# A change to a kernel

A Trainium2 kernel in raw Bass. Each change is traced through the code before it is run; then its result is given, and at the end why.

## The inputs

From the reference program:

~~~python
kernel_name = 'mk_vit_tower_d1_tok_img768_r4_67b490'
~~~

The reference program's inputs, by name, type and shape:

~~~text
x: float32 [64, 3, 128, 128]
L0_tok_conv_w: float32 [192, 3, 16, 16]
L0_tok_conv_b: float32 [192]
L0_tok_wq: float32 [192, 192]
L0_tok_bq: float32 [192]
L0_tok_wk: float32 [192, 192]
L0_tok_bk: float32 [192]
L0_tok_wv: float32 [192, 192]
L0_tok_bv: float32 [192]
L0_tok_wo: float32 [192, 192]
L0_tok_bo: float32 [192]
L0_attn_ln_gamma: float32 [192]
L0_attn_ln_beta: float32 [192]
L0_attn_uv_W: float32 [192, 896]
L0_attn_uv_b: float32 [896]
L0_attn_gamma_qk: float32 [2, 128]
L0_attn_beta_qk: float32 [2, 128]
L0_attn_w_rel: float32 [255]
L0_attn_o_W: float32 [384, 192]
L0_attn_o_b: float32 [192]
L0_ffn_Wr: float32 [8, 192]
L0_ffn_W1: float32 [8, 768, 192]
L0_ffn_b1: float32 [8, 768]
L0_ffn_W2: float32 [8, 192, 768]
L0_ffn_b2: float32 [8, 192]
L0_ffn_sW1: float32 [768, 192]
L0_ffn_sb1: float32 [768]
L0_ffn_sW2: float32 [192, 768]
L0_ffn_sb2: float32 [192]
~~~

## The kernel

This version passes the check below. Parts that the changes do not touch are left out, as marked.

~~~python
import math
from contextlib import ExitStack
import concourse.bass as bass
from concourse import mybir
F32 = mybir.dt.float32
F32R = mybir.dt.float32r
I32 = mybir.dt.int32
U32 = mybir.dt.uint32
ALU = mybir.AluOpType
ACT = mybir.ActivationFunctionType
AX = mybir.AxisListType
P = 128
B, CH, IMG, PATCH = 64, 3, 128, 16
EMB, HEADS = 192, 12
L = (IMG // PATCH) ** 2
T = B * L
HD = EMB // HEADS
PAIRS = HEADS // 2
GT = 512
G = T // GT
SUB = GT // P
NT = T // P
KP = CH * PATCH * PATCH // P
# ... lines 24 to 26 left out
REST = 97
E_GAU, S_GAU = 384, 128
EC = E_GAU // P
NE, TOPK = 8, 2
HID = 4 * EMB
HK = HID // P
SLOT = 2 * P
SLOTS = (T * TOPK) // SLOT + NE - 1
ROW = EMB + 2
# ... lines 36 to 39 left out
HT, HS = GT // 2, SUB // 2
REGION = T
PIECE = REGION // G
BATCHES = ((0, NT - 2 * SUB), (NT - 2 * SUB, NT))
BT = NT - 2 * SUB
HALVES = 2 * G
HP = HK // 2
MIXED = 6
def declare(nc):
    shapes = dict(
        patches=[G, P, KP, GT], w_conv=[P, KP, EMB], b_conv=[P, 2], w_qkv=[P, 3, 3 * EMB],
        head_mask=[P, 2], w_o=[HC + 1, 2, EMB], w_uv=[P, 3, WUV], ln_gamma=[P, 3], ln_beta=[P, 2, REST],
        qk_gain=[P, 2, 2], qk_shift=[P, 2, 2], rope=[P, 2, L], rel_bias=[P, P], w_gau=[P, EC, EMB],
        b_gau=[1, EMB], w_route=[P, 2, NE], w1=[NE, P, 3, HID], w2=[P, NE, HK, EMB], b2=[1, NE * EMB],
        ws1=[P, 3, HID], ws2=[P, HK, EMB], bs2=[1, EMB], consts=[P, 2 * P + 2 * NE + SLOTS + 2],
    )
    d = {k: nc.dram_tensor(k, s, F32, kind="ExternalInput").ap() for k, s in shapes.items()}
    d["pad_rows"] = nc.dram_tensor("pad_rows", [PIECE, ROW], F32, kind="ExternalInput").ap()
    d["token_ids"] = nc.dram_tensor("token_ids", [P, NT], F32, kind="ExternalInput").ap()
    d["out"] = nc.dram_tensor("out", [T + SLOT, EMB], F32, kind="ExternalOutput").ap()
    d["x3t"] = nc.dram_tensor("x3t", [G, P, 2, GT], F32, kind="Internal").ap()
    d["h2"] = nc.dram_tensor("h2_of_groups", [G, P, SUB, EMB], F32, kind="Internal").ap()
    d["slot_rows"] = nc.dram_tensor("slot_rows", [NE * REGION + SLOT, ROW], F32, kind="Internal").ap()
# ... lines 63 to 68 left out
class Floor:
    def __init__(self, nc, at):
        self.nc, self.at = nc, at
    def __call__(self, name, shape, dt=F32):
        t = self.nc.alloc_sbuf_tensor_at(name, shape, dt, offset=self.at)
        self.at += -(-4 * math.prod(shape[1:]) // 32) * 32
        return t
def flat(t):
    return t[:].rearrange("p a b -> p (a b)") if len(t.shape) == 3 else t[:].rearrange("p a b c -> p (a b c)")
class Packed:
    def __init__(self, sb, name, cols):
# ... lines 80 to 82 left out
        self.rest = sb(name + "_rest", [REST, cols], F32R)
# ... lines 84 to 91 left out
def round_weights(act, w, raw, done):
    act.activation(w.hi[:], raw[0], ACT.Copy).then_inc(done, 1)
    act.activation(w.both[:], raw[1], ACT.Copy).then_inc(done, 1)
    act.activation(w.rest[:], raw[2][0:REST], ACT.Copy).then_inc(done, 1)
def rest_of_weights(dve, w, raw, rounded, done):
    dve.wait_ge(rounded, 1)
    dve.tensor_tensor(w.lo[:], raw[0], w.hi[:].bitcast(F32), ALU.subtract).then_inc(done, 1)
    dve.wait_ge(rounded, 3)
    dve.tensor_tensor(w.rest[0:TAIL], raw[2][0:TAIL], w.rest[0:TAIL].bitcast(F32), ALU.subtract).then_inc(done, 1)
    dve.tensor_tensor(w.rest[REST - 1:REST], raw[2][REST - 1:REST], w.rest[REST - 1:REST].bitcast(F32), ALU.subtract).then_inc(done, 1)
def build_program(nc, d):
    with ExitStack() as whole:
        psum = whole.enter_context(nc.psum_tensor("psum", [P, 8, 512], F32))
        tower(nc, d, whole, psum)
def tower(nc, d, scope, psum):
    def sem(name):
        return scope.enter_context(nc.semaphore(name))
    kept = Floor(nc, -(-nc.sbuf_base // 32) * 32)
    w2_flat = kept("w2_sb", [P, NT * ROW + KP * GT])
    w2 = w2_flat[:, 0:NE * HK * EMB].rearrange("p (e c n) -> p e c n", c=HK, n=EMB)
# ... lines 112 to 118 stand in the diff
    experts_iota = consts[:, 2 * P:2 * P + NE]
    region_starts = consts[:, 2 * P + NE:2 * P + 2 * NE]
    slot_starts = consts[:, 2 * P + 2 * NE:2 * P + 2 * NE + SLOTS + 1]
    not_bias_hi = consts[:, 2 * P + 2 * NE + SLOTS + 1:2 * P + 2 * NE + SLOTS + 2]
    b_conv = kept("b_conv_sb", [P, 2])
    head_mask = kept("head_mask_sb", [P, 2])
    gamma = kept("gamma_sb", [P, 3])
    qk_gain = kept("qk_gain_sb", [P, 2, 2])
    qk_shift = kept("qk_shift_sb", [P, 2, 2])
# ... lines 128 to 136 left out
    ones_at = kept.at
    rope = kept("rope_sb", [P, 2, L])
    conv_at = kept.at
# ... lines 140 to 143 left out
    qkv_at = kept.at
    w_qkv = Packed(kept, "w_qkv", 3 * EMB)
    tok = Packed(kept, "tok", GT)
    qk_at = kept.at
# ... lines 148 to 151 left out
    softmax_at = kept.at
# ... lines 153 to 157 left out
    att_end = kept.at
# ... lines 159 to 162 left out
    uv_end = kept.at
# ... lines 164 to 170 left out
    beta = h1_plus[:].rearrange("p s e -> p (s e)")[:, 0:2 * REST].rearrange("p (j r) -> p j r", r=REST)
# ... lines 172 to 180 left out
    h2 = kept("h2", [P, SUB, EMB])
    x3 = kept("x3", [P, SUB, EMB])
    x3_t = gated[:, 0:2]
    end_at = kept.at
    ones = Floor(nc, ones_at)("ones", [P, P])
    after_conv = Floor(nc, conv_at)
    ws1 = Packed(after_conv, "ws1", HID)
    xs_t = Packed(after_conv, "xs_t", HT)
    y_slot_at = after_conv.at
    x3_in = after_conv("x3_in", [P, 2, HT])
    out_rows = after_conv("out_rows", [P, 2, HS, EMB])
    y_slot = Floor(nc, y_slot_at)("y_slot", [P, 2, 2, EMB])
    assert after_conv.at <= qkv_at
    after_qkv = Floor(nc, qkv_at)
    h_t_at = after_qkv.at
    hs_hi = after_qkv("hs_hi", [P, HK, HT], F32R)
    hs_lo = after_qkv("hs_lo", [P, HK, HT], F32R)
    h_t = Floor(nc, h_t_at)("h_t", [P, 2, HK, SLOT])
    bs2 = after_qkv("bs2_sb", [P, EMB])
    rows_f = after_qkv("rows_f", [P, TOPK, NT])
    rows = after_qkv("rows", [P, TOPK, NT], U32)
    gate = after_qkv("gate", [P, 3, NT])
# ... lines 203 to 205 left out
    slot_expert = after_qkv("slot_expert", [1, SLOTS + 1], I32)
    slot_row_f = after_qkv("slot_row_f", [1, SLOTS + 1])
    slot_row = after_qkv("slot_row", [1, SLOTS + 1], I32)
    padded_i = after_qkv("padded_i", [1, NE], I32)
    padded = after_qkv("padded", [1, NE])
    ends = after_qkv("ends", [1, 2, NE])
    jump = after_qkv("jump", [1, NE])
    tokens = after_qkv("tokens", [P, 2], U32)
    assert after_qkv.at <= qk_at
# ... lines 215 to 221 stand in the diff
    mask = after_scores("mask", [P, BT, NE])
    place = after_scores("place", [P, BT, NE])
    x_slot = Floor(nc, x_slot_at)("x_slot", [P, 2, 2, ROW])
    top = after_scores("top", [P, TOPK, BT])
    at_expert = after_scores("at_expert", [P, BT])
    gap = after_scores("gap", [P, BT])
# ... lines 228 to 234 stand in the diff
    RANKS = 4
    PARTS = ((0, BT // 2), (BT // 2, BT), (BT, NT))
    def of_expert(e, i, n=P):
        return w1[0:n, 4 * HID * e + HID * i:4 * HID * e + HID * (i + 1)]
    def hs_bank(n):
        return (2, 3)[n % 2] if n < HP * MIXED else (2, 3, 6, 7)[n % 4]
    def ys_bank(m):
        return (0, 1)[m % 2] if m < HS * MIXED else (0, 1, 5)[m % 3]
    def before(bank, n):
        return max((m + 1 for m in range(n) if bank(m) == bank(n)), default=0)
# ... lines 245 to 251 left out
    pads_in, ws1_in, ws2_in, bs2_in = sem("pads_in"), sem("ws1_in"), sem("ws2_in"), sem("bs2_in")
# ... lines 253 to 267 left out
    probs_t_act, probs_t_dve = sem("probs_t_act"), sem("probs_t_dve")
    inv_ready, att_ready, att_t_ready, h1_ready = sem("inv_ready"), sem("att_ready"), sem("att_t_ready"), sem("h1_ready")
    stat_step, var1_ready, coef_step, coef1_ready = sem("stat_step"), sem("var1_ready"), sem("coef_step"), sem("coef1_ready")
    xn_ready, h1_plus_act, h1_plus_ready = sem("xn_ready"), sem("h1_plus_act"), sem("h1_plus_ready")
    tanh_ready, silu_ready = sem("tanh_ready"), sem("silu_ready")
    rope_1_ready, rope_2_half, rope_2_ready, rope_ready = sem("rope_1_ready"), sem("rope_2_half"), sem("rope_2_ready"), sem("rope_ready")
    biased_ready, kern_ready, gated_ready = sem("biased_ready"), sem("kern_ready"), sem("gated_ready")
    h2_ready, var2_ready, coef2_ready, x3_ready, x3_t_ready = sem("h2_ready"), sem("var2_ready"), sem("coef2_ready"), sem("x3_ready"), sem("x3_t_ready")
# ... lines 276 to 282 stand in the diff
    ones_ready, mask_ready, ranks_done, route_step = sem("ones_ready"), sem("mask_ready"), sem("ranks_done"), sem("route_step")
    ranks_read = sem("ranks_read")
    gates_ready = sem("gates_ready")
    gap_ready, gap_exp, table_ready = sem("gap_ready"), sem("gap_exp"), sem("table_ready")
    rows_ready, gate_set, base_set = sem("rows_ready"), sem("gate_set"), sem("base_set")
    sent = [[sem(f"sent{q}_{k}") for k in range(TOPK)] for q in range(len(PARTS))]
# ... lines 289 to 300 stand in the diff
    w_conv_raw = probs[:].rearrange("p s a h k -> p (s a h k)")[:, 0:KP * EMB].rearrange("p (c n) -> p c n", n=EMB)
    patch_weights = [(w_conv_raw, d["w_conv"]), (b_conv, d["b_conv"])]
    qkv_weights = [(t, d["w_qkv"][:, i]) for i, t in enumerate(qkv_raw)]
    weights = [(t, d["w_uv"][:, i]) for i, t in enumerate(uv_raw)]
    weights += [
        (head_mask, d["head_mask"]),
        (w_o, d["w_o"]), (gamma, d["ln_gamma"]), (beta, d["ln_beta"]),
        (qk_gain, d["qk_gain"]), (qk_shift, d["qk_shift"]), (rope, d["rope"]), (rel_bias, d["rel_bias"]),
        (w_gau, d["w_gau"]), (w_route, d["w_route"]), (consts, d["consts"]),
# ... lines 310 to 328 left out
    def v_dest(half, i):
        t = v_ones[64 * i:64 * i + 64, 2 * half:2 * half + 2, :, i, :]
        return t.rearrange("p s a (h e) -> p (s a) h e", e=VH)[:, :, :, 0:HD]
    def v_src(half, i):
        t = psum[64 * i:64 * i + 64, half, 0:2 * EMB]
# ... lines 334 to 347 left out
    def _(sp):
# ... lines 349 to 360 left out
        def store_h2(g):
            sp.wait_ge(h2_ready, 2 * g + 2)
            sp.dma_start(d["h2"][bass.ds(g, 1)].rearrange("a p s e -> p (a s) e"), h2[:]).then_inc(h2_kept, 16)
# ... lines 364 to 369 left out
        def fill_pads(g):
            regions = d["slot_rows"][0:NE * REGION, :].rearrange("(e p) w -> e p w", p=REGION)
            piece = regions[:, bass.ds(PIECE * g, PIECE), :].rearrange("e (a p) w -> a e (p w)", a=16)
            pads = d["pad_rows"].rearrange("(a p) w -> a (p w)", a=16).unsqueeze(1).broadcast_to([16, NE, PIECE // 16 * ROW])
# ... lines 374 to 388 left out
        fill_pads(G - 1)
        def load_x3(h):
            g, half = h // 2, h % 2
            sp.wait_ge(x3_t_kept, 32 * g + 32)
            t = slice(HT * half, HT * half + HT)
            for j, n in ((0, P), (1, TAIL)):
                sp.dma_start(x3_in[0:n, j, :], d["x3t"][g, 0:n, j, t]).then_inc(x3t_in, 16)
        def load_h2(h):
# ... lines 397 to 417 stand in the diff
        sp.wait_ge(patches_split, KP * G)
        for i, t in enumerate(ws1_raw):
            sp.dma_start(t, d["ws1"][:, i]).then_inc(ws1_in, 16)
        store_h2(G - 3)
        sp.wait_ge(chunk_done, KP * G)
        load_x3(0)
        load_h2(0)
# ... lines 425 to 438 stand in the diff
                sp.wait_ge(x_lo, 2 * h + 2)
                load_x3(h + 1)
# ... lines 441 to 449 stand in the diff
                sp.wait_ge(part[k], 16 * (b - a))
        sp.wait_ge(table_ready, 1)
        load(0, 0)
        load(1, 1)
        with sp.Fori(0, (SLOTS - 1) // 2) as i:
            sp.wait_ge(x_turned, 2 * i + 1)
            sp.wait_ge(meta_ready, 2 * i + 1)
            load(2 * i + 2, 0)
# ... lines 458 to 460 left out
        sp.wait_ge(out_stored, 16 * HALVES)
    @block.gpsimd
    def _(pool):
# ... lines 464 to 472 left out
        for n, (of, value) in enumerate(((slice(TAIL, REST), 0.0), (slice(TAIL, TAIL + 1), 1.0), (slice(REST - 1, REST), 1.0))):
# ... lines 474 to 523 left out
        def load_w2(experts):
            for e in experts:
                pool.dma_start(w2[:, e], d["w2"][:, e]).then_inc(w2_in, 16)
# ... lines 527 to 540 left out
        for n, (tile, value) in enumerate(((ones[:], 1.0), (x3_in[TAIL:REST, 1, :], 0.0), (x3_in[TAIL:TAIL + 1, 1, :], 1.0),
                                           (x3_in[REST - 1:REST, 1, :], 1.0))):
# ... lines 543 to 554 left out
        send(1, 0, 2)
        all_sent(0, 0)
        put_gates(0, 1)
        send(0, 1, 3)
        all_sent(1, 0)
        put_gates(1, 1)
        send(1, 1, 4)
        pool.wait_ge(x3_kept, 16 * G)
        pool.wait_ge(rows_ready, 2)
# ... lines 564 to 572 stand in the diff
        put_gates(2, 1)
        send(2, 1, 6)
# ... lines 575 to 581 stand in the diff
            apart(pool, pool_passed)
            pool.tensor_copy(meta[:, bass.ds(s, 1)].rearrange("p a j w -> p (a j) w"), x_slot[:, par, :, EMB:ROW]).then_inc(meta_ready, 1)
        def add_rows(s, par, half):
            take_meta(s + 1, 1 - par, half + par)
            pool.wait_ge(meta_ready, s + 1)
            least(pool, added, 32 * s)
            for j in range(2):
                apart(pool, pool_passed)
                pool.tensor_copy(tokens[:, j:j + 1], meta[:, bass.ds(s, 1), j, 1]).then_inc(tokens_ready, 1)
# ... lines 591 to 600 left out
    def _(act):
        def round_patches(g, chunks=(0, KP)):
            least(act, patches_in, 16 * g)
            for c in range(*chunks):
# ... lines 605 to 607 left out
                act.activation(patch_hi[:, c % RING, :], patches[:, c, :], ACT.Copy).then_inc(patches_rounded, 1)
# ... lines 609 to 617 left out
        def q_a_out(g):
            least(act, scores_done, SUB * g)
            act.wait_ge(qk_done, 3 * g + 1)
            for h in range(2):
                act.activation(q_a[:, :, h, :], images(psum[:, 2, :]), ACT.Copy, scale=head_mask[:, h:h + 1]).then_inc(qk_by_act, 1)
        def k_out(g):
            act.wait_ge(qk_done, 3 * g + 2)
            for a in range(2):
                act.activation(k_b[32 * a:32 * a + 32, a, :], psum[64 + 32 * a:96 + 32 * a, 3, :], ACT.Copy).then_inc(qk_by_act, 1)
            act.wait_ge(qk_done, 3 * g + 3)
            for a in range(2):
                act.activation(k_a[32 * a:32 * a + 32, a, :], psum[32 * a:32 * a + 32, 4, :], ACT.Copy).then_inc(qk_by_act, 1)
        def v_out(g, half):
            least(act, pv_done, SUB * g)
            act.wait_ge(v_done, 2 * g + half + 1)
            for i in range(2):
                act.activation(v_dest(half, i), v_src(half, i), ACT.Copy).then_inc(v_ready, 1)
# ... lines 635 to 638 left out
        def probs_t_out(g, s):
            act.wait_ge(probs_turned, SUB * g + s + 1)
            least(act, pv_done, SUB * g + s - 1)
            act.activation(probs_t[:, s % 2, 0:3, :], psum[:, score_banks(s), 0:384], ACT.Copy).then_inc(probs_t_act, 1)
        def att_t_out(g, s):
            act.wait_ge(att_turned, SUB * g + s + 1)
            least(act, proj_done, SUB * g + s - 1)
            act.activation(att_t[0:HC, s % 2, :, :].rearrange("p h (i q) -> p i h q", i=2),
                           psum[0:HC, 5, 0:2 * P].rearrange("p (i h q) -> p i h q", i=2, h=2), ACT.Copy)\
               .then_inc(att_t_ready, 1)
        def h1_out(g, s):
# ... lines 650 to 652 left out
            act.activation(h1[:, s, :], psum[:, 5, 2 * P:2 * P + EMB], ACT.Copy).then_inc(h1_ready, 1)
# ... lines 654 to 659 left out
        def xn_t_out(g, j):
            act.wait_ge(xn_turned, 2 * g + j + 1)
            least(act, uv_done, 9 * g)
            for part in ([xn_t.hi[:]] if j == 0 else [xn_t.both[0:TAIL], xn_t.rest[0:TAIL]]):
                act.activation(part, psum[0:part.shape[0], 6 + j, :], ACT.Copy).then_inc(xn_hi, 1)
# ... lines 665 to 670 left out
        def x3_t_out(g, j):
# ... lines 672 to 675 left out
            act.activation(x3_t[0:n, j, :], psum[0:n, 5, :], ACT.Copy).then_inc(x3_t_ready, 1)
        def x3_out(g):
# ... lines 678 to 680 left out
            for s in range(SUB):
                act.activation(x3[:, s, :], h2[:, s, :], ACT.Identity, scale=coef2[:, 1, s:s + 1],
# ... lines 683 to 760 left out
        def store_h2(g):
            act.wait_ge(h2_ready, 2 * g + 2)
            act.dma_start(d["h2"][g], h2[:]).then_inc(h2_kept, 16)
# ... lines 764 to 766 left out
        def store_x3_t(g):
            act.wait_ge(x3_t_ready, 2 * g + 2)
            for j, n in ((0, P), (1, TAIL)):
                act.dma_start(d["x3t"][g, 0:n, j, :], x3_t[0:n, j, :]).then_inc(x3_t_kept, 16)
        def shared_weights(i):
            act.wait_ge(ws1_in, 48)
            act.wait_ge(chunk_done, KP * G)
            tile, raw = ((ws1.hi[:], ws1_raw[0]), (ws1.both[:], ws1_raw[1]), (ws1.rest[:], ws1_raw[2][0:REST]))[i]
            act.activation(tile, raw, ACT.Copy).then_inc(shared_hi, 1)
# ... lines 776 to 782 stand in the diff
        def x_hi_out(h):
            act.wait_ge(x3t_in, 32 * (h + 1))
            least(act, hs_done, HP * h)
            act.activation(xs_t.hi[:], x3_in[:, 0, :], ACT.Copy).then_inc(x_hi, 1)
            for part in (xs_t.both[0:TAIL], xs_t.rest[0:TAIL]):
                act.activation(part, x3_in[0:TAIL, 1, :], ACT.Copy).then_inc(x_hi, 1)
        def hs_hi_out(h, pairs=range(HP)):
            least(act, ys_done, HS * h)
            act.wait_ge(v_done, 2 * G)
            for b in pairs:
# ... lines 793 to 800 stand in the diff
                act.wait_ge(route_done, 2 * G)
# ... lines 802 to 812 stand in the diff
            act.activation(gate[:, 2, a:b], gap[:, 0:b - a], ACT.Exp).then_inc(gap_exp, 1)
        def last(g):
            b = g - 1
            residual(b)
            exp(g, 2)
            att_t_out(g, 0)
            tanh_of(b, 5)
            h1_out(g, 0)
            shared_weights(0)
            att_t_out(g, 1)
            exp(g, 3)
            tanh_of(b, 6)
            h1_out(g, 1)
            shared_weights(1)
            probs_t_out(g, 2)
            tanh_of(b, 7)
            shared_weights(2)
            probs_t_out(g, 3)
# ... lines 831 to 836 stand in the diff
            hs_hi_out(0, (1,))
            att_t_out(g, 3)
# ... lines 839 to 845 stand in the diff
            hs_hi_out(1)
            x_hi_out(2)
            tanh_of(g, 0)
            store_h2(b)
            x3_out(b)
            store_x3(b)
            tanh_of(g, 1)
            x3_t_out(b, 0)
# ... lines 854 to 860 left out
            hs_hi_out(2, (2,))
            x_hi_out(3)
            residual(g)
            tanh_of(g, 5)
            tanh_of(g, 6)
            hs_hi_out(3, (0,))
            tanh_of(g, 7)
            hs_hi_out(3, (1,))
# ... lines 869 to 874 stand in the diff
            x3_out(g)
            store_x3(g)
            hs_hi_out(5, (0,))
            x3_t_out(g, 0)
            hs_hi_out(5, (1,))
            x3_t_out(g, 1)
# ... lines 881 to 896 stand in the diff
        act.wait_ge(const_ready, N_CONST)
        act.wait_ge(qkv_in, 48)
        round_weights(act, w_qkv, qkv_raw, qkv_hi)
        act.wait_ge(rows_set, 3)
        for t in (tok, xn_t):
            act.activation(t.rest[TAIL:REST], biased[TAIL:REST].rearrange("p s n -> p (s n)"), ACT.Copy).then_inc(rows_copied, 1)
        conv_out(0, 0)
        conv_out(0, 1)
# ... lines 905 to 915 left out
        def x_t_out(s):
            act.wait_ge(x_turned, s + 1)
            least(act, h_done, HK // 2 * s)
            act.activation(xs_t.hi[:], psum[:, RANKS, 0:SLOT], ACT.Copy).then_inc(x_t_hi, 1)
            for part in (xs_t.both[0:TAIL], xs_t.rest[0:TAIL]):
                act.activation(part, psum[0:TAIL, RANKS, SLOT:2 * SLOT], ACT.Copy).then_inc(x_t_hi, 1)
        def h_out(s, par, b):
            least(act, y_done, 2 * s - 2)
            act.wait_ge(h_done, HK // 2 * s + b + 1)
            act.activation(h_t[:, par, 2 * b:2 * b + 2, :].rearrange("p c t -> p (c t)"), h_pair(b), ACT.Relu).then_inc(h_by_act, 1)
        def y_out(s):
            act.wait_ge(meta_ready, s + 1)
            least(act, added, 32 * s)
            for j in range(2):
                act.wait_ge(y_plain_ready, 2 * s + j + 1)
                act.activation(y_slot[:, j, 1, :], y_slot[:, j, 0, :], ACT.Copy, scale=meta[:, bass.ds(s, 1), j, 0]).then_inc(y_ready, 1)
        def w1_out(s):
            e = act.value_load(slot_expert[0:1, bass.ds(s, 1)], min_val=0, max_val=NE - 1)
            least(act, h_done, HK // 2 * s)
            for now, i in ((ws1.hi, 0), (ws1.both, 2)):
                act.activation(now[:], w1[:, bass.ds(4 * HID * e + HID * i, HID)], ACT.Copy).then_inc(w1_by_act, 1)
        def step(s, par, half):
# ... lines 938 to 942 left out
        act.wait_ge(hs_done, HP * HALVES)
# ... lines 944 to 946 left out
        act.wait_ge(w1_lo, 2 * NE)
# ... lines 948 to 951 left out
        act.wait_ge(out_stored, 16 * HALVES)
# ... lines 953 to 955 left out
    def _(pe):
# ... lines 957 to 984 left out
        def v(g, half):
            for s in range(2):
                t = P * (2 * half + s)
                m = product(pe, psum[:, half, EMB * s:EMB * s + EMB], tok.activations(slice(t, t + P)),
# ... lines 989 to 1073 left out
        def gau(g, half, xn_count):
# ... lines 1075 to 1077 left out
            for s in (2 * half, 2 * half + 1):
                for c in range(EC):
                    m = mm(psum[:, 7 - half, EMB * (s % 2):EMB * (s % 2) + EMB], gated[:, c, P * s:P * s + P],
# ... lines 1081 to 1192 left out
        def hs(h, pairs=range(HP)):
            if h == 0 and 0 in pairs:
                pe.wait_ge(shared_hi, 3)
                pe.wait_ge(shared_lo, 2)
# ... lines 1197 to 1199 left out
            if h == MIXED:
# ... lines 1201 to 1210 left out
        def ys(h, subtiles=range(HS)):
            if h == 0 and 0 in subtiles:
                pe.wait_ge(shared_hi, 4)
                pe.wait_ge(shared_lo, 3)
                pe.wait_ge(probs_t_act, SUB * G)
                pe.wait_ge(probs_t_dve, SUB * G)
            for s in subtiles:
                m = HS * h + s
# ... lines 1219 to 1221 left out
                for c in range(HK):
                    if c % 2 == 0:
                        pe.wait_ge(hs_lo_ready, HP * h + c // 2 + 1)
                    for i, (h_part, w_part) in enumerate(((hs_hi, ws2_hi), (hs_hi, ws2_lo), (hs_lo, ws2_hi))):
                        mul = pe.matmul(psum[:, ys_bank(m), 0:EMB], h_part[:, c, P * s:P * s + P], w_part[:, c, :],
                                        start=(c == 0 and i == 0), stop=(c == HK - 1 and i == 2))
# ... lines 1228 to 1237 left out
        def last(g):
# ... lines 1239 to 1313 left out
            for h in range(MIXED, HALVES):
                hs(h)
                if h == MIXED:
# ... lines 1317 to 1331 left out
        for n in range(2):
            for j in range(2):
                k = TAIL if j else P
                m = mm(psum[0:REST, 6 + n, :], beta[0:k, j, :], uv_raw[j][0:k, 512 * n:512 * n + 512], j == 0, j == 1)
# ... lines 1336 to 1345 left out
        def turn_x(s, par, half):
            pe.wait_ge(x_slot_in[par], 16 * (half + 1))
# ... lines 1348 to 1352 left out
        def h(s):
# ... lines 1354 to 1357 left out
            for b in range(HK // 2):
# ... lines 1359 to 1363 left out
        def y(s, par, e):
            pe.wait_ge(h_by_act, 2 * s + 2)
            pe.wait_ge(h_by_dve, s + 1)
            for j in range(2):
                least(pe, y_plain_ready, 2 * s + j - 1)
                for c in range(HK):
                    m = pe.matmul(psum[:, j, 0:EMB], h_t[:, par, c, P * j:P * j + P],
                                  w2[:, bass.ds(e, 1), c, :].rearrange("p a n -> p (a n)"), start=(c == 0), stop=(c == HK - 1))
                m.then_inc(y_done, 1)
        def step(s, par, half):
            before = expert(s - 1)
            h(s)
            turn_x(s + 1, 1 - par, half + par)
# ... lines 1377 to 1381 left out
        pe.wait_ge(w2_in, 16 * NE)
        pe.wait_ge(table_ready, 1)
        pe.wait_ge(shared_ready, HS * HALVES)
# ... lines 1385 to 1387 left out
    def _(dve):
# ... lines 1389 to 1399 left out
        def fold_norm():
# ... lines 1401 to 1403 left out
            raw = uv_raw[2][0:REST].rearrange("p (a b) -> p a b", a=2)
            fold(dve.scalar_tensor_tensor(raw, raw, gamma[0:REST, 2:3], psum[0:REST, 6:8, :], ALU.mult, ALU.add), N_FOLDS)
        def split_patches(g, chunks=(0, KP)):
            for c in range(*chunks):
                dve.wait_ge(patches_rounded, KP * g + c + 1)
                dve.tensor_tensor(patch_lo[:, c % RING, :], patches[:, c, :], patch_hi[:, c % RING, :].bitcast(F32), ALU.subtract).then_inc(patches_split, 1)
        def tok_lo_out(g, j):
# ... lines 1411 to 1414 left out
            dve.scalar_tensor_tensor(lo, psum[0:n, j, :], b_conv[0:n, j:j + 1], hi.bitcast(F32), ALU.add, ALU.subtract).then_inc(tok_lo, 1)
        def xn_lo_out(g, j):
# ... lines 1417 to 1419 left out
            dve.tensor_tensor(lo, psum[0:hi.shape[0], 6 + j, :], hi.bitcast(F32), ALU.subtract).then_inc(xn_lo, 1)
# ... lines 1421 to 1428 left out
        def shift(g, s):
# ... lines 1430 to 1435 left out
            dve.tensor_tensor(probs[:, s % 2].rearrange("p a i k -> p i a k"), x, top.unsqueeze(3).broadcast_to([P, 2, PAIRS, L]), ALU.subtract)\
# ... lines 1437 to 1466 left out
        def xn_out(g):
            dve.wait_ge(coef1_ready, 2 * g + 2)
            least(dve, xn_turned, 2 * g)
            for s in range(SUB):
                dve.tensor_scalar(xn[:, s, :], h1[:, s, :], mean_var1[:, s, 0:1], coef[:, 7, s:s + 1],
                                  ALU.subtract, ALU.mult).then_inc(xn_ready, 1)
# ... lines 1473 to 1505 left out
        def h2_out(g, half):
            dve.wait_ge(gau_done, 2 * g + half + 1)
            dve.wait_ge(h1_plus_ready, g + 1)
            least(dve, h2_kept, 16 * g)
            s = slice(2 * half, 2 * half + 2)
            dve.tensor_tensor(h2[:, s, :], psum[:, 7 - half, 0:2 * EMB].rearrange("p (s e) -> p s e", e=EMB),
                              h1_plus[:, s, :], ALU.add).then_inc(h2_ready, 1)
        def moments2(g, stat_base):
            dve.wait_ge(h2_ready, 2 * g + 2)
            least(dve, coef2_ready, g)
            for s in range(SUB):
                dve.bn_stats(stats2[:, s, :], h2[:, s, :]).then_inc(stat_step, 1)
# ... lines 1518 to 1612 left out
        def pick(batch, k):
            a, b = BATCHES[batch]
            n = b - a
            logits, at = logits_all[:, a:b], at_expert[:, 0:n]
# ... lines 1617 to 1622 left out
            link(dve.tensor_reduce(at, place[:, 0:n], AX.X, ALU.min))
            link(dve.tensor_tensor(chosen[:, k, 0:n], by_token(experts_iota, n), by_expert(at, n), ALU.is_equal))
            if k == 0:
                link(dve.scalar_tensor_tensor(logits, chosen[:, 0, 0:n], -FAR, logits, ALU.mult, ALU.add))
            else:
                dve.tensor_tensor(gap[:, 0:n], top[:, 1, 0:n], top[:, 0, 0:n], ALU.subtract).then_inc(gap_ready, 1)
                dve.tensor_tensor(mask[:, 0:n], chosen[:, 0, 0:n], chosen[:, 1, 0:n], ALU.add).then_inc(mask_ready, 1)
        def read_ranks(batch):
# ... lines 1631 to 1636 left out
            link(dve.tensor_tensor(place[:, 0:n], ranks, running[:, 0, 0:n], ALU.subtract))
# ... lines 1638 to 1641 left out
        def prefix(batch):
            n = BATCHES[batch][1] - BATCHES[batch][0]
            at, hop = 0, 1
            while hop < n:
                link(dve.tensor_tensor(running[:, 1 - at, hop:n], running[:, at, hop:n], running[:, at, 0:n - hop], ALU.add))
                link(dve.tensor_copy(running[:, 1 - at, 0:hop], running[:, at, 0:hop]))
                at, hop = 1 - at, 2 * hop
            return at
        def place_rows(batch, at):
            a, b = BATCHES[batch]
            n = b - a
            link(dve.tensor_tensor(place[:, 0:n], place[:, 0:n], running[:, at, 0:n], ALU.add))
            link(dve.tensor_tensor(place[:, 0:n], place[:, 0:n], by_token(counts[:, batch, :], n), ALU.add))
            link(dve.tensor_tensor(counts[:, batch + 1, :], counts[:, batch, :], running[:, at, n - 1, :], ALU.add))
            for k in range(TOPK):
                link(dve.tensor_tensor(running[:, 1 - at, 0:n], chosen[:, k, 0:n], place[:, 0:n], ALU.mult))
                link(dve.tensor_reduce(rows_f[:, k, a:b], running[:, 1 - at, 0:n], AX.X, ALU.add))
# ... lines 1659 to 1665 left out
            dve.tensor_tensor(gate[:, 1, a:b], gate[:, 2, a:b], gate[:, 0, a:b], ALU.mult).then_inc(gates_ready, 1)
        def rest_lo(rest, raw):
            return dve.scalar_tensor_tensor(rest, rest.bitcast(F32), not_bias_hi[0:REST], raw, ALU.mult, ALU.add)
        def shared_weights(i):
            if i == 0:
                dve.wait_ge(shared_hi, 1)
                dve.tensor_tensor(ws1.lo[:], ws1_raw[0], ws1.hi[:].bitcast(F32), ALU.subtract).then_inc(shared_lo, 1)
            elif i == 1:
                dve.wait_ge(shared_hi, 3)
# ... lines 1675 to 1681 stand in the diff
        def x_lo_out(h):
            dve.wait_ge(x_hi, 3 * h + 3)
            least(dve, hs_done, HP * h)
            dve.tensor_tensor(xs_t.lo[:], x3_in[:, 0, :], xs_t.hi[:].bitcast(F32), ALU.subtract).then_inc(x_lo, 1)
            dve.tensor_tensor(xs_t.both[TAIL:P], x3_in[0:TAIL, 1, :], xs_t.both[0:TAIL].bitcast(F32), ALU.subtract).then_inc(x_lo, 1)
        def hs_lo_out(h, pairs=range(HP)):
            least(dve, ys_done, HS * h)
            for b in pairs:
                n, cols = HP * h + b, slice(SLOT * 2 * b, SLOT * 2 * (b + 1))
                dve.wait_ge(hs_hi_ready, n + 1)
                dve.scalar_tensor_tensor(flat(hs_lo)[:, cols], psum[:, hs_bank(n), :], 0.0, flat(hs_hi)[:, cols].bitcast(F32), ALU.max, ALU.subtract)\
# ... lines 1693 to 1699 stand in the diff
            for s in subtiles:
                m = HS * h + s
                dve.wait_ge(ys_done, m + 1)
                row = out_rows[:, h % 2, s, :]
                dve.scalar_tensor_tensor(row, psum[:, ys_bank(m), 0:EMB], 0.1 * TOPK, row, ALU.mult, ALU.add)\
# ... lines 1705 to 1713 stand in the diff
            link(dve.tensor_scalar(padded_i[:], padded[:], float(SLOT - 1), None, ALU.add))
            link(dve.tensor_single_scalar(padded_i[:], padded_i[:], -SLOT, ALU.bitwise_and))
            link(dve.tensor_copy(padded[:], padded_i[:]))
            link(dve.tensor_copy(ends[:, 0], padded[:]))
            last = 0
            for hop in (1, 2, 4):
                link(dve.tensor_tensor(ends[:, 1 - last, hop:], ends[:, last, hop:], ends[:, last, :NE - hop], ALU.add))
                link(dve.tensor_copy(ends[:, 1 - last, :hop], ends[:, last, :hop]))
                last = 1 - last
# ... lines 1723 to 1731 left out
        def last(g):
# ... lines 1733 to 1736 left out
            shift(g, 3)
            kern_out(b)
            silu(b, 6)
            shared_weights(0)
            probs_t_out(g, 2)
            silu(b, 7)
            normalise(g, 2)
            shared_weights(1)
            probs_t_out(g, 3)
# ... lines 1746 to 1751 stand in the diff
            hs_lo_out(0, (1,))
            gate_out(b, 1)
            pick(0, 1)
            gate_out(b, 2)
            for s in range(SUB):
                moments1(g, s)
# ... lines 1758 to 1764 stand in the diff
            h2_out(b, 0)
            xn_lo_out(g, 0)
            xn_lo_out(g, 1)
            ys_out(0)
            h2_out(b, 1)
            moments2(b, 16 * g)
            hs_lo_out(1)
            x_lo_out(2)
            silu(g, 0)
            at = prefix(0)
            silu(g, 1)
            place_rows(0, at)
# ... lines 1777 to 1797 left out
            hs_lo_out(3, (2,))
            x_lo_out(4)
            gate_out(g, 0)
            ys_out(3, (0,))
            gate_out(g, 1)
            ys_out(3, (1,))
            gate_out(g, 2)
            hs_lo_out(4)
            x_lo_out(5)
# ... lines 1807 to 1817 stand in the diff
            x_lo_out(7)
            read_ranks(1)
            at = prefix(1)
# ... lines 1821 to 1835 stand in the diff
        dve.wait_ge(const_ready, N_CONST)
        rest_of_weights(dve, w_qkv, qkv_raw, qkv_hi, qkv_lo)
        tok_lo_out(0, 0)
        tok_lo_out(0, 1)
        dve.wait_ge(weights_in, ALL_WEIGHTS)
        rotary_tables()
        qk_out(0)
        shift(0, 0)
        shift(0, 1)
# ... lines 1845 to 1850 left out
        def x_lo_of_slot(s):
            dve.wait_ge(x_t_hi, 3 * s + 3)
            least(dve, h_done, HK // 2 * s)
            dve.tensor_tensor(xs_t.lo[:], psum[:, RANKS, 0:SLOT], xs_t.hi[:].bitcast(F32), ALU.subtract).then_inc(x_t_lo, 1)
            dve.tensor_tensor(xs_t.both[TAIL:P], psum[0:TAIL, RANKS, SLOT:2 * SLOT], xs_t.both[0:TAIL].bitcast(F32), ALU.subtract).then_inc(x_t_lo, 1)
        def h_out(s, par):
            least(dve, y_done, 2 * s - 2)
            dve.wait_ge(h_done, HK // 2 * s + 2)
# ... lines 1859 to 1866 left out
        def w1_out(s):
            e = dve.value_load(slot_expert[0:1, bass.ds(s, 1)], min_val=0, max_val=NE - 1)
            least(dve, h_done, HK // 2 * s)
            for now, i, n in ((ws1.lo, 1, P), (ws1.rest, 3, REST)):
                dve.tensor_copy(now[:], w1[0:n, bass.ds(4 * HID * e + HID * i, HID)]).then_inc(w1_by_dve, 1)
        def step(s, par, half):
# ... lines 1873 to 1877 left out
        dve.wait_ge(b2_in, 16)
        dve.wait_ge(hs_done, HP * HALVES)
        x_lo_of_slot(0)
        w1_out(0)
        dve.wait_ge(w1_hi, 3 * NE)
# ... lines 1883 to 1885 left out
        dve.wait_ge(out_stored, 16 * HALVES)
        slots(dve, step)
        y_out(SLOTS - 1)
def lay_out(x):
# ... lines 1890 to 1898 left out
    def packed(w, bias):
# ... lines 1900 to 1902 left out
        t[TAIL, 2] = t[REST - 1, 2] = bias
# ... lines 1904 to 1921 left out
    ln_beta = np.zeros((P, 2, REST), np.float32)
    ln_beta[:, 0, [TAIL, REST - 1]] = a["L0_attn_ln_beta"][:P, None]
    ln_beta[:TAIL, 1, [TAIL, REST - 1]] = a["L0_attn_ln_beta"][P:, None]
# ... lines 1925 to 1929 left out
    half = S_GAU // 2
    inv_freq = np.power(np.float32(10000.0), -np.arange(half, dtype=np.float32) / half).astype(np.float32)
# ... lines 1932 to 1945 left out
    pad_rows = np.zeros((PIECE, ROW), np.float32)
    pad_rows[:, EMB + 1] = T + np.arange(PIECE) % SLOT
    token_ids = (np.arange(NT)[None, :] * P + np.arange(P)[:, None]).astype(np.float32)
    w1 = np.stack([packed(a["L0_ffn_W1"][e].T, a["L0_ffn_b1"][e]) for e in range(NE)])
    w2 = a["L0_ffn_W2"].transpose(0, 2, 1).reshape(NE, HK, P, EMB).transpose(2, 0, 1, 3)
    w = dict(
# ... lines 1952 to 1955 left out
        w_route=w_route, w1=w1, w2=w2, b2=a["L0_ffn_b2"].reshape(1, -1),
        ws1=packed(a["L0_ffn_sW1"].T, a["L0_ffn_sb1"]), ws2=a["L0_ffn_sW2"].T.reshape(HK, P, EMB).transpose(1, 0, 2),
# ... lines 1958 to 1967 left out
~~~

## The check

Each version is built for the chip and then run in the instruction-level simulator with its race detector on. The run must end, and the outputs must be finite and agree with the reference within bounds. A version can fail by a data race, a semaphore race, a deadlock, NaN or inf, wrong values, a read of memory that it has not written, or a refusal by the build. The simulator fills memory that was never written with NaN and refuses most reads of bytes that still belong to an earlier tile.

## Change 1, to the kernel above

~~~diff
--- before.py
+++ after.py
@@ -112,7 +112,6 @@
     x3_all = w2_flat[:, 0:NT * ROW].rearrange("p (t w) -> p t w", w=ROW)
     patches = w2_flat[:, NT * ROW:NT * ROW + KP * GT].rearrange("p (c t) -> p c t", t=GT)
     ws1_raw = [w2_flat[:, NT * ROW + HID * i:NT * ROW + HID * i + HID] for i in range(3)]
-    ws2_raw = w2_flat[:, NT * ROW:NT * ROW + HK * EMB].rearrange("p (c n) -> p c n", n=EMB)
     logits_all = kept("logits_all", [P, NT, NE])
     consts = kept("consts_sb", [P, 2 * P + 2 * NE + SLOTS + 2])
     ident, tri = consts[:, 0:P], consts[:, P:2 * P]
@@ -215,7 +214,9 @@
     after_scores = Floor(nc, qk_at)
     ws2_hi = after_scores("ws2_hi", [P, HK, EMB], F32R)
     ws2_lo = after_scores("ws2_lo", [P, HK, EMB], F32R)
+    b2_at = after_scores.at
     b2 = after_scores("b2_sb", [P, NE, EMB])
+    ws2_raw = Floor(nc, b2_at)("ws2_raw", [P, HK, EMB])
     x_slot_at = after_scores.at
     chosen = after_scores("chosen", [P, TOPK, BT, NE])
     running = after_scores("running", [P, 2, BT, NE])
@@ -228,7 +229,7 @@
     counts = after_scores("counts", [P, 3, NE])
     assert after_scores.at <= softmax_at
     after_softmax = Floor(nc, softmax_at)
-    w1_raw = [after_softmax(f"w1_raw{i}", [P, HID]) for i in range(3)]
+    w1_raw = [[after_softmax(f"w1_raw{i}", [P, HID])[:] for i in range(3)], ws1_raw]
     w1_at = after_softmax.at
     w1 = after_softmax("w1", [P, NE * 4 * HID], F32R)
     assert w1_at + 16 * HID <= att_end and w1_at + 3 * 16 * HID <= uv_end and after_softmax.at <= end_at
@@ -276,7 +277,7 @@
     logits_read, coef2_step = sem("logits_read"), sem("coef2_step")
     dve_passed, pe_passed = sem("dve_passed"), sem("pe_passed")
     h2_kept, x3_kept, x3_t_kept = sem("h2_kept"), sem("x3_kept"), sem("x3_t_kept")
-    x3t_in, b2_in, w2_in, h2_loaded = sem("x3t_in"), sem("b2_in"), sem("w2_in"), sem("h2_loaded")
+    x3t_in, b2_in, w2_in, h2_loaded = sem("x3t_in"), sem("b2_in"), sem("w2_in"), [sem("h2_loaded0"), sem("h2_loaded1")]
     shared_hi, shared_lo, one_rows_copied, bias_scaled = sem("shared_hi"), sem("shared_lo"), sem("one_rows_copied"), sem("bias_scaled")
     x_hi, x_lo, hs_done, hs_hi_ready, hs_lo_ready = sem("x_hi"), sem("x_lo"), sem("hs_done"), sem("hs_hi_ready"), sem("hs_lo_ready")
     ys_done, h2_plus, shared_ready, out_stored = sem("ys_done"), sem("h2_plus"), sem("shared_ready"), sem("out_stored")
@@ -289,12 +290,14 @@
     meta_ready = sem("meta_ready")
     x_slot_in = [sem("x_slot_in0"), sem("x_slot_in1")]
     x_turned, x_t_hi, x_t_lo = sem("x_turned"), sem("x_t_hi"), sem("x_t_lo")
-    w1_main_in, w1_tail_in, w1_hi, w1_lo = sem("w1_main_in"), sem("w1_tail_in"), sem("w1_hi"), sem("w1_lo")
+    w1_in, w1_hi, w1_lo = [sem("w1_in0"), sem("w1_in1")], sem("w1_hi"), sem("w1_lo")
     w1_by_act, w1_by_dve = sem("w1_by_act"), sem("w1_by_dve")
     h_done, h_by_act, h_by_dve = sem("h_done"), sem("h_by_act"), sem("h_by_dve")
     y_done, y_plain_ready, y_ready = sem("y_done"), sem("y_plain_ready"), sem("y_ready")
     tokens_ready, added, pool_passed = sem("tokens_ready"), sem("added"), sem("pool_passed")
-    FIRST_W1 = MIXED + 1
+    RAW_OF = (0, 1, 0, 1, 0, 1, 0, 0)
+    EARLIER_RAW = tuple(max((i for i in range(e) if RAW_OF[i] == RAW_OF[e]), default=-1) for e in range(NE))
+    W1_HALF = 4
     qkv_raw = [v_nat[:].rearrange("p s e -> p (s e)")[:, 3 * EMB * i:3 * EMB * i + 3 * EMB] for i in range(2)]
     qkv_raw.append(u_t[:].rearrange("p c t -> p (c t)")[:, 0:3 * EMB])
     uv_raw = [t[:].rearrange("p q t -> p (q t)") for t in (base, rope_1, rope_2)]
@@ -397,21 +400,17 @@
             g, half = h // 2, h % 2
             sp.wait_ge(h2_kept, 16 * g + 16)
             least(sp, out_stored, 16 * (h - 1))
-            sp.dma_start(out_rows[:, half], d["h2"][g, :, HS * half:HS * half + HS, :]).then_inc(h2_loaded, 16)
+            sp.dma_start(out_rows[:, half], d["h2"][g, :, HS * half:HS * half + HS, :]).then_inc(h2_loaded[half], 16)
         def store(h):
             sp.wait_ge(shared_ready, HS * h + HS)
             sp.dma_start(d["out"][HT * h:HT * h + HT, :].rearrange("(s p) e -> p s e", p=P), out_rows[:, h % 2]).then_inc(out_stored, 16)
-        def load_w1_main(e):
-            if e > 0:
-                sp.wait_ge(w1_hi, 3 * e - 2)
-                sp.wait_ge(w1_lo, 2 * e - 1)
-            sp.dma_start(w1_raw[0][:], d["w1"][e, :, 0, :]).then_inc(w1_main_in, 16)
-        def load_w1_tail(e):
-            if e > 0:
-                sp.wait_ge(w1_hi, 3 * e)
-                sp.wait_ge(w1_lo, 2 * e)
-            for i, n in ((1, P), (2, REST)):
-                sp.dma_start(w1_raw[i][0:n], d["w1"][e, 0:n, i, :]).then_inc(w1_tail_in, 16)
+        def load_w1(e):
+            if EARLIER_RAW[e] >= 0:
+                sp.wait_ge(w1_hi, 3 * EARLIER_RAW[e] + 3)
+                sp.wait_ge(w1_lo, 2 * EARLIER_RAW[e] + 2)
+            raw = w1_raw[RAW_OF[e]]
+            for i, n in ((0, P), (1, P), (2, REST)):
+                sp.dma_start(raw[i][0:n], d["w1"][e, 0:n, i, :]).then_inc(w1_in[RAW_OF[e]], 16)
         def load(s, par):
             row = sp.value_load(slot_row[0:1, bass.ds(s, 1)], min_val=0, max_val=NE * REGION)
             sp.dma_start(x_slot[:, par], d["slot_rows"][bass.ds(row, SLOT), :].rearrange("(j p) w -> p j w", p=P)).then_inc(x_slot_in[par], 16)
@@ -425,14 +424,13 @@
         sp.wait_ge(v_done, 2 * G)
         sp.dma_start(bs2[:], d["bs2"].broadcast_to([P, EMB])).then_inc(bs2_in, 16)
         store_x3(G - 3)
-        sp.wait_ge(shared_hi, 3)
-        sp.wait_ge(shared_lo, 2)
-        sp.dma_start(ws2_raw, d["ws2"]).then_inc(ws2_in, 16)
         sp.wait_ge(scores_done, SUB * G)
+        sp.dma_start(ws2_raw[:], d["ws2"]).then_inc(ws2_in, 16)
+        sp.wait_ge(shared_lo, 3)
         sp.dma_start(b2[:].rearrange("p e n -> p (e n)"), d["b2"].broadcast_to([P, NE * EMB])).then_inc(b2_in, 16)
         sp.wait_ge(proj_done, SUB * G)
-        load_w1_main(0)
-        load_w1_tail(0)
+        load_w1(0)
+        load_w1(1)
         for h in range(HALVES):
             if h + 1 < HALVES:
                 sp.wait_ge(x_hi, 3 * h + 3)
@@ -441,9 +439,8 @@
             if h > 0:
                 load_h2(h)
                 store(h - 1)
-            if FIRST_W1 <= h < FIRST_W1 + NE - 1:
-                load_w1_main(h - FIRST_W1 + 1)
-                load_w1_tail(h - FIRST_W1 + 1)
+            if W1_HALF < h < W1_HALF + NE - 1:
+                load_w1(h - W1_HALF + 1)
         store(HALVES - 1)
         for (a, b), part in zip(PARTS, sent):
             for k in range(TOPK):
@@ -564,9 +561,6 @@
         pool.wait_ge(gates_ready, 2)
         put_gates(2, 0)
         send(2, 0, 5)
-        pool.wait_ge(shared_hi, 4)
-        pool.wait_ge(shared_lo, 3)
-        load_w2(range(6, NE))
         all_sent(0, 1)
         load_w2(range(0, 2))
         all_sent(2, 0)
@@ -575,7 +569,9 @@
         all_sent(1, 1)
         load_w2(range(2, 4))
         all_sent(2, 1)
-        load_w2(range(4, 6))
+        pool.wait_ge(w1_hi, 3 * 6)
+        pool.wait_ge(w1_lo, 2 * 6)
+        load_w2(range(4, NE))
         pool.wait_ge(out_stored, 16 * HALVES)
         def take_meta(s, par, half):
             pool.wait_ge(x_slot_in[par], 16 * (half + 1))
@@ -776,7 +772,7 @@
         def shared_weights_2():
             act.wait_ge(ws2_in, 16)
             act.wait_ge(scores_done, SUB * G)
-            act.activation(ws2_hi[:], ws2_raw, ACT.Copy).then_inc(shared_hi, 1)
+            act.activation(ws2_hi[:], ws2_raw[:], ACT.Copy).then_inc(shared_hi, 1)
         def one_rows():
             act.wait_ge(ones_ready, 4)
             act.activation(xs_t.rest[TAIL:REST], x3_in[TAIL:REST, 1, :], ACT.Copy).then_inc(one_rows_copied, 1)
@@ -793,8 +789,8 @@
                 n = HP * h + b
                 act.wait_ge(hs_done, n + 1)
                 act.activation(flat(hs_hi)[:, SLOT * 2 * b:SLOT * 2 * (b + 1)], psum[:, hs_bank(n), :], ACT.Relu).then_inc(hs_hi_ready, 1)
-        def w1_main_hi(e):
-            act.wait_ge(w1_main_in, 16 * (e + 1))
+        def w1_hi_out(e):
+            act.wait_ge(w1_in[RAW_OF[e]], 48 * RAW_OF[0:e + 1].count(RAW_OF[e]))
             if e == 1:
                 act.wait_ge(uv_done, 9 * G)
             if e == 3:
@@ -802,11 +798,9 @@
                 act.wait_ge(x3_t_kept, 32 * G)
                 act.wait_ge(x3_kept, 16 * G)
                 act.wait_ge(h2_kept, 16 * G)
-            act.activation(of_expert(e, 0), w1_raw[0][:], ACT.Copy).then_inc(w1_hi, 1)
-        def w1_tail_hi(e):
-            act.wait_ge(w1_tail_in, 32 * (e + 1))
-            act.activation(of_expert(e, 3, REST), w1_raw[2][0:REST], ACT.Copy).then_inc(w1_hi, 1)
-            act.activation(of_expert(e, 2), w1_raw[1][:], ACT.Copy).then_inc(w1_hi, 1)
+            act.activation(of_expert(e, 0), w1_raw[RAW_OF[e]][0], ACT.Copy).then_inc(w1_hi, 1)
+            act.activation(of_expert(e, 3, REST), w1_raw[RAW_OF[e]][2][0:REST], ACT.Copy).then_inc(w1_hi, 1)
+            act.activation(of_expert(e, 2), w1_raw[RAW_OF[e]][1], ACT.Copy).then_inc(w1_hi, 1)
         def gate_exp(batch):
             a, b = BATCHES[batch]
             act.wait_ge(gap_ready, batch + 1)
@@ -831,6 +825,7 @@
             one_rows()
             x_hi_out(0)
             tanh_of(b, 8)
+            shared_weights_2()
             att_t_out(g, 2)
             hs_hi_out(0, (0,))
             h1_out(g, 2)
@@ -839,7 +834,6 @@
             h1_out(g, 3)
             hs_hi_out(0, (2,))
             x_hi_out(1)
-            shared_weights_2()
             gate_exp(0)
             xn_t_out(g, 0)
             xn_t_out(g, 1)
@@ -869,6 +863,7 @@
             tanh_of(g, 8)
             hs_hi_out(3, (2,))
             x_hi_out(4)
+            w1_hi_out(0)
             hs_hi_out(4)
             x_hi_out(5)
             store_h2(g)
@@ -881,16 +876,15 @@
             store_x3_t(g)
             hs_hi_out(5, (2,))
             x_hi_out(6)
+            w1_hi_out(1)
             for h in range(MIXED, HALVES):
-                e = h - MIXED
                 hs_hi_out(h)
                 if h + 1 < HALVES:
                     x_hi_out(h + 1)
                 if h == MIXED:
                     gate_exp(1)
-                if e < NE:
-                    w1_main_hi(e)
-                    w1_tail_hi(e)
+                if h - W1_HALF < NE:
+                    w1_hi_out(h - W1_HALF)
         act.wait_ge(patch_weights_in, 32)
         act.activation(w_conv_hi[:], w_conv_raw, ACT.Copy).then_inc(w_conv_rounded, 1)
         round_patches(0)
@@ -1675,7 +1669,7 @@
                 rest_lo(ws1.rest[:], ws1_raw[2][0:REST]).then_inc(shared_lo, 1)
             else:
                 dve.wait_ge(shared_hi, 4)
-                dve.tensor_tensor(ws2_lo[:], ws2_raw, ws2_hi[:].bitcast(F32), ALU.subtract).then_inc(shared_lo, 1)
+                dve.tensor_tensor(ws2_lo[:], ws2_raw[:], ws2_hi[:].bitcast(F32), ALU.subtract).then_inc(shared_lo, 1)
         def shared_bias():
             dve.wait_ge(bs2_in, 16)
             dve.tensor_scalar(bs2[:], bs2[:], 0.1 * TOPK, None, ALU.mult).then_inc(bias_scaled, 1)
@@ -1693,7 +1687,7 @@
                    .then_inc(hs_lo_ready, 1)
         def ys_out(h, subtiles=range(HS)):
             if 0 in subtiles:
-                dve.wait_ge(h2_loaded, 16 * (h + 1))
+                dve.wait_ge(h2_loaded[h % 2], 16 * (h // 2 + 1))
                 dve.wait_ge(bias_scaled, 1)
                 dve.tensor_tensor(out_rows[:, h % 2], out_rows[:, h % 2], bs2[:].unsqueeze(1).broadcast_to([P, HS, EMB]), ALU.add).then_inc(h2_plus, 1)
                 dve.wait_ge(h2_plus, h + 1)
@@ -1705,9 +1699,9 @@
                    .then_inc(shared_ready, 1)
         def w1_lo_out(e):
             dve.wait_ge(w1_hi, 3 * e + 1)
-            dve.tensor_tensor(of_expert(e, 1), w1_raw[0][:], of_expert(e, 0).bitcast(F32), ALU.subtract).then_inc(w1_lo, 1)
+            dve.tensor_tensor(of_expert(e, 1), w1_raw[RAW_OF[e]][0], of_expert(e, 0).bitcast(F32), ALU.subtract).then_inc(w1_lo, 1)
             dve.wait_ge(w1_hi, 3 * e + 2)
-            rest_lo(of_expert(e, 3, REST), w1_raw[2][0:REST]).then_inc(w1_lo, 1)
+            rest_lo(of_expert(e, 3, REST), w1_raw[RAW_OF[e]][2][0:REST]).then_inc(w1_lo, 1)
         def slot_experts():
             head = slice(0, 1)
             link(dve.tensor_tensor(padded[:], counts[head, 2, :], region_starts[head], ALU.subtract))
@@ -1746,6 +1740,7 @@
             x_lo_out(0)
             silu(b, 8)
             pick(0, 0)
+            shared_weights(2)
             hs_lo_out(0, (0,))
             gate_out(b, 0)
             normalise(g, 3)
@@ -1758,7 +1753,6 @@
             moments1_end(g, 16 * g - 8)
             hs_lo_out(0, (2,))
             x_lo_out(1)
-            shared_weights(2)
             xn_out(g)
             shared_bias()
             read_ranks(0)
@@ -1807,11 +1801,13 @@
             h2_out(g, 0)
             h2_out(g, 1)
             moments2(g, 16 * g + 8)
+            w1_lo_out(0)
             ys_out(4)
             hs_lo_out(5)
             x_lo_out(6)
             logits_out(g)
             ys_out(5)
+            w1_lo_out(1)
             pick(1, 0)
             pick(1, 1)
             hs_lo_out(6)
@@ -1821,15 +1817,16 @@
             place_rows(1, at)
             gates(1)
             ys_out(6)
+            w1_lo_out(2)
             for h in range(MIXED + 1, HALVES):
                 hs_lo_out(h)
                 if h + 1 < HALVES:
                     x_lo_out(h + 1)
-                if h - MIXED - 1 < NE:
-                    w1_lo_out(h - MIXED - 1)
-                if h == HALVES - 2:
+                if h == W1_HALF + NE:
                     slot_experts()
                 ys_out(h)
+                if h - W1_HALF < NE:
+                    w1_lo_out(h - W1_HALF)
         dve.wait_ge(w_conv_rounded, 1)
         dve.tensor_tensor(w_conv_lo[:], w_conv_raw, w_conv_hi[:].bitcast(F32), ALU.subtract).then_inc(w_conv_split, 1)
         split_patches(0)
~~~

### Trace

1. The hunks in the diff's order.
- `ws2_raw` leaves `w2_flat` and is placed on the bytes of `b2` (`b2_at`).
- `w1_raw` becomes two sets: the old three tiles, and `ws1_raw` inside `w2_flat`.
- `h2_loaded` becomes one semaphore per half. `w1_main_in` and `w1_tail_in` become `w1_in[0]` and `w1_in[1]`.
- `RAW_OF`, `EARLIER_RAW` and `W1_HALF = 4` are new.
- SP: `load_h2`, `load_w1`, the waits among the `ws2`/`b2`/`w1` loads, and the trips that load w1.
- Pool: `load_w2(range(6, NE))` goes with its two waits, and `load_w2(range(4, NE))` now waits for w1_hi 18 and w1_lo 12.
- ACT: `w1_hi_out` replaces two functions, `shared_weights_2` moves earlier, and w1 splits start at half 4.
- DVE: `shared_weights(2)`, `w1_lo_out` and `slot_experts` move earlier.

2. Bytes of `ws2_raw`. It takes HK*EMB = 1152 floats, `b2` takes 1536, so it lies inside `b2`, between `ws2_lo` and `chosen`. The allocated end is unchanged. Its DMA follows `sp.wait_ge(scores_done, SUB * G)`, the same guard that `b2` had. The old waits shared_hi 3 and shared_lo 2 protected `ws1_raw`, which the DMA no longer overwrites. The tiles between `qk_at` and `softmax_at` are in left-out lines, but the region and its scores_done guard are the ones used for `b2` and `ws2_hi`.

3. Is `b2` written over `ws2_raw` too early? Readers are ACT (`ws2_hi`, shared_hi 4) and DVE (`ws2_lo`, shared_lo 3). DVE waits for shared_hi 4 first, so SP's `wait_ge(shared_lo, 3)` covers both readers. The counts still run 1, 2, 3, 4 on ACT and 1, 2, 3 on DVE, each in its engine's program order.

4. Can the early `shared_weights_2` close a cycle? ACT waits for ws2_in 16. SP needs scores_done 32, which ACT's own preceding `exp(g, 3)` already required. SP's other steps after the pads concern groups 0 and G-3, patches_split, chunk_done and v_done 2*G. None needs `att_t_out(g, 2)` or later. DVE's `shared_weights(2)` stands after `silu(b, 8)` and `pick(0, 0)`; ACT reaches shared_hi 4 after `tanh_of(b, 8)`, which needs nothing from beyond that DVE point. SP then waits for shared_lo 3 and proj_done 32, and ACT has issued `h1_out(g, 3)` before `x_hi_out(1)` asks for the next x3. No cycle.

5. The second raw set. `ws1_raw` spans floats 6208 to 8512 of `w2_flat`. `load_w1(1)` follows shared_lo 3, so all shared-weight reads are done. `x3_all` ends at 6208, so Pool's sends do not touch it. Each entry is an AP; `[0:n]` and `[0:REST]` on it are legal, and set 0 gains `[:]` to match.

6. `EARLIER_RAW` by hand: (-1, -1, 0, 1, 2, 3, 4, 6). `load_w1(2)` waits for w1_hi 3, w1_lo 2; `load_w1(5)` for 12 and 8; `load_w1(7)` for 21 and 14. Every load thus waits for all reads of the previous content. Waits on `w1_in[0]`: e=0 48, e=2 96, e=4 144, e=6 192, e=7 240. On `w1_in[1]`: 48, 96, 144 for e=1, 3, 5. The Trainium skill's DMA page warns that two loads in flight on one semaphore can fill each other's count. Here three DMAs of one expert are awaited together at their full sum, and the next expert of that set starts only after consumption, so the warning is met.

7. SP trips. The condition `4 < h < 11` gives h = 5..10 and experts 2..7; with 0 and 1 before the loop all eight load once. At h=5: `load_x3(6)`, `load_h2(5)`, `store(4)`, then `load_w1(2)` needing DVE's `w1_lo_out(0)`, which stands before `ys_out(4)`. At h=6 `load_w1(3)` needs w1_lo 4, given after `ys_out(5)`. At h=7 `load_w1(4)` needs w1_lo 6, given after `ys_out(6)`.

8. ACT trips. Experts 0 and 1 are split before the loop, expert h-4 at h = 6..11, ending with 7. At h=6, `w1_hi_out(2)` needs SP's h=5 load, which needs only expert 0. `gate_exp(1)` in that trip waits for `pick(1, 1)`, after `w1_lo_out(1)`, whose w1_hi increments ACT issued before the loop.

9. The tight trip is expert 7. SP at h=10 blocks for w1_lo 14, from DVE's `w1_lo_out(6)` after `ys_out(10)`. Before blocking, SP has issued `load_x3(11)`, `load_h2(10)` and `store(9)`. ACT at h=10 runs `hs_hi_out(10)`, `x_hi_out(11)`, `w1_hi_out(6)`; DVE runs `hs_lo_out(10)`, `x_lo_out(11)`, `ys_out(10)`. None needs SP's h=11. PE's loop body is partly left out; even `hs(11)` before `ys(10)` has its inputs. Then `w1_hi_out(7)` at h=11 finds 240. It closes.

10. Does an earlier split overwrite live bytes of the old tower? Expert 0 ends at w1_at + 16*HID, asserted at or below `att_end`; its raw load follows proj_done 32. Experts 1 and 2 end below `uv_end`, and `uv_done` 72 is awaited at e=1; ACT is by then past `x3_t_out(g, 1)`, hence past the last `h2_out`. Expert 3 at h=7 waits for route_done, x3_t_kept, x3_kept and h2_kept, all for the full count. h2_ready and coef2 chains put DVE's last reads before route_done. The tile list is left out, but the guards cover the asserted boundaries.

11. Pool. Experts 4..7 of `w2` cover floats 4608 to 9216. All parts are sent, which frees `x3_all` to 6208. w1_hi 18 and w1_lo 12 mean experts 0..5 are split, so set 1's last user, expert 5, is done; experts 6 and 7 use set 0. `load_w2(range(0, 2))` reaches 2304, below 12*194 = 2328; `range(2, 4)` reaches 4608, below 4656. SP and ACT do not wait for Pool's w2 loads while producing those counts.

12. `h2_loaded`. Half h waits for 16*(h//2 + 1) on its own semaphore: h=0 16, h=1 16, h=15 128. `load_h2(h)` waits for out_stored 16*(h-1), so `store(h-2)`, and with it the earlier load of that half, is complete. Only one load per semaphore is in flight.

13. `slot_experts` at h = 12 follows `place_rows(1, at)`, which writes `counts[:, 2]`. It runs once, since 7 <= 12 < 16. Its tiles are separate from `hs_hi`, `hs_lo` and `bs2`. DVE's w1 trips give experts 3..7 at h = 7..11, after 0, 1 and 2, so `w1_lo` keeps its order.

14. Weighing. No fault was found. The riskiest new access is the DMA of w1 rows and later of `w2` into `ws1_raw`'s bytes. It is closed by `sp.wait_ge(shared_lo, 3)`, the `EARLIER_RAW` waits, `pool.wait_ge(w1_hi, 3 * 6)` and `pool.wait_ge(w1_lo, 2 * 6)`. The residual doubt lies in left-out tiles under expert 0's early write. The forecast is a pass.

Verdict before the run: it passes the check (chance of passing: 84 in 100).

### Result

The version passed the check.

## Why change 1 passed

A near version failed with a semaphore race:

~~~text
SemaphoreRace: Activation (I-1866) waits for semaphore $226 w1_tail_in >= 32, which can be met by SP (I-294) (incremented it to 32) and also by SP (I-297) (incremented it to 64): on hardware the wait may pass after either.
~~~

From that version to this one (the hunks that bear on the fault; 3 others are left out):

~~~diff
--- before.py
+++ after.py
@@ -291,5 +291,5 @@
     x_slot_in = [sem("x_slot_in0"), sem("x_slot_in1")]
     x_turned, x_t_hi, x_t_lo = sem("x_turned"), sem("x_t_hi"), sem("x_t_lo")
-    w1_main_in, w1_tail_in, w1_hi, w1_lo = sem("w1_main_in"), sem("w1_tail_in"), sem("w1_hi"), sem("w1_lo")
+    w1_in, w1_hi, w1_lo = [sem("w1_in0"), sem("w1_in1")], sem("w1_hi"), sem("w1_lo")
     w1_by_act, w1_by_dve = sem("w1_by_act"), sem("w1_by_dve")
     h_done, h_by_act, h_by_dve = sem("h_done"), sem("h_by_act"), sem("h_by_dve")
@@ -410,7 +410,6 @@
                 sp.wait_ge(w1_lo, 2 * EARLIER_RAW[e] + 2)
             raw = w1_raw[RAW_OF[e]]
-            sp.dma_start(raw[0], d["w1"][e, :, 0, :]).then_inc(w1_main_in, 16)
-            for i, n in ((1, P), (2, REST)):
-                sp.dma_start(raw[i][0:n], d["w1"][e, 0:n, i, :]).then_inc(w1_tail_in, 16)
+            for i, n in ((0, P), (1, P), (2, REST)):
+                sp.dma_start(raw[i][0:n], d["w1"][e, 0:n, i, :]).then_inc(w1_in[RAW_OF[e]], 16)
         def load(s, par):
             row = sp.value_load(slot_row[0:1, bass.ds(s, 1)], min_val=0, max_val=NE * REGION)
@@ -792,5 +791,5 @@
                 act.activation(flat(hs_hi)[:, SLOT * 2 * b:SLOT * 2 * (b + 1)], psum[:, hs_bank(n), :], ACT.Relu).then_inc(hs_hi_ready, 1)
         def w1_hi_out(e):
-            act.wait_ge(w1_main_in, 16 * (e + 1))
+            act.wait_ge(w1_in[RAW_OF[e]], 48 * RAW_OF[0:e + 1].count(RAW_OF[e]))
             if e == 1:
                 act.wait_ge(uv_done, 9 * G)
@@ -801,5 +800,4 @@
                 act.wait_ge(h2_kept, 16 * G)
             act.activation(of_expert(e, 0), w1_raw[RAW_OF[e]][0], ACT.Copy).then_inc(w1_hi, 1)
-            act.wait_ge(w1_tail_in, 32 * (e + 1))
             act.activation(of_expert(e, 3, REST), w1_raw[RAW_OF[e]][2][0:REST], ACT.Copy).then_inc(w1_hi, 1)
             act.activation(of_expert(e, 2), w1_raw[RAW_OF[e]][1], ACT.Copy).then_inc(w1_hi, 1)
~~~

The change puts two experts' w1 loads in flight at once: `load_w1(0)` and `load_w1(1)` both have `EARLIER_RAW` of -1, so SP issues them back to back. The near version counted both experts' tail loads on one semaphore. `act.wait_ge(w1_tail_in, 32 * (e + 1))` at e = 0 wants 32, but expert 0's two tail DMAs and expert 1's two add up to 64 with no wait between. The message names SP (I-294), which reached 32, and SP (I-297), which reached 64, as either able to meet that wait.

The passing version counts per raw set: `.then_inc(w1_in[RAW_OF[e]], 16)`. ACT waits for `48 * RAW_OF[0:e + 1].count(RAW_OF[e])`, the full sum of all loads issued on that semaphore so far. The next load into a set waits for w1_hi and w1_lo of that set's previous expert, so it cannot add to the count early.

In the kernel before the change, one semaphore was safe because `load_w1_tail` waited for `w1_hi` at 3 * e, which ACT reaches only after its wait for the previous tails. The deciding rule is in the message. The Trainium skill's DMA page states the same hazard for the chip: two DMAs in flight on one semaphore can fill each other's count, so each in-flight slot needs its own.

The trace in hindsight. The forecast was right. Step 6 decided it: it computed `EARLIER_RAW` as (-1, -1, 0, 1, 2, 3, 4, 6), the set 0 waits as 48, 96, 144, 192, 240 and the set 1 waits as 48, 96, 144, and applied the shared-semaphore warning. Step 2 on neighbouring tiles, step 9 on PE's loop body and step 10 on the tower's tiles and DVE's last reads rested partly on left-out lines; the pass settles those doubts for the simulator only.

To carry over. When a load is double-buffered so that a second transfer may start before the first is consumed, check that each buffer has its own semaphore (or that the second transfer's increments are ordered after the wait for the first, or after the first's own increments), that the wait asks for the full sum issued on it, and that the next load into that buffer waits for the previous content's readers.
